# A change to a kernel

A Trainium2 kernel in raw Bass. Each change is traced through the code before it is run; then its result is given, and at the end why.

## The inputs

From the reference program:

~~~python
kernel_name = 'mk_seq_postln_d4_jaxref_r8_fc1d3a'
~~~

The reference program's inputs, by name, type and shape:

~~~text
L0_attn_x: float32 [4, 512, 128]
L0_attn_w_qkv: float32 [128, 384]
L0_attn_ln_w: float32 [128]
L0_attn_w_proj: float32 [128, 128]
L0_ffn_router_weight: float32 [16, 128]
L0_ffn_e_bias: float32 [16]
L0_ffn_gate_w: float32 [16, 64, 128]
L0_ffn_up_w: float32 [16, 64, 128]
L0_ffn_down_w: float32 [16, 128, 64]
L0_ffn_sh_gate_w: float32 [128, 128]
L0_ffn_sh_up_w: float32 [128, 128]
L0_ffn_sh_down_w: float32 [128, 128]
L1_attn_Wq: float32 [24, 128]
L1_attn_Wk: float32 [24, 128]
L1_attn_Wv: float32 [128, 128]
L1_attn_Wo: float32 [128, 128]
L1_attn_scale: float32 []
L1_ffn_w_g: float32 [128, 8]
L1_ffn_c_fc: float32 [8, 128, 512]
L1_ffn_c_proj: float32 [8, 512, 128]
L2_attn_w_aq: float32 [128, 8, 128]
L2_attn_w_ak: float32 [128, 8, 128]
L2_attn_w_av: float32 [128, 8, 128]
L2_attn_w_ao: float32 [8, 128, 128]
L2_ffn_positions: int32 [128]
L2_ffn_theta: float32 [32]
L2_ffn_gamma1: float32 [128]
L2_ffn_gamma2: float32 [128]
L2_ffn_q_w: float32 [128, 1024]
L2_ffn_q_b: float32 [1024]
L2_ffn_k_w: float32 [128, 1024]
L2_ffn_k_b: float32 [1024]
L2_ffn_v_w: float32 [128, 1024]
L2_ffn_v_b: float32 [1024]
L2_ffn_o_w: float32 [1024, 128]
L2_ffn_o_b: float32 [128]
L2_ffn_router_w: float32 [128, 31]
L2_ffn_router_b: float32 [31]
L2_ffn_sh_w1: float32 [128, 128]
L2_ffn_sh_b1: float32 [128]
L2_ffn_sh_w2: float32 [128, 128]
L2_ffn_sh_b2: float32 [128]
L2_ffn_re_w1: float32 [31, 128, 128]
L2_ffn_re_b1: float32 [31, 128]
L2_ffn_re_w2: float32 [31, 128, 128]
L2_ffn_re_b2: float32 [31, 128]
L3_attn_W_in: float32 [512, 128]
L3_attn_conv_w: float32 [256, 1, 4]
L3_attn_conv_b: float32 [256]
L3_attn_W_gates: float32 [512, 256]
L3_attn_b_gates: float32 [512]
L3_attn_forget_base: float32 [256]
L3_attn_W_out: float32 [128, 256]
L3_attn_gamma1: float32 [128]
L3_attn_gamma2: float32 [128]
L3_attn_W_grow: float32 [512, 128]
L3_attn_W_shrink: float32 [128, 256]
L3_ffn_task_ids: int32 [4]
L3_ffn_gw1: float32 [128, 256]
L3_ffn_gb1: float32 [256]
L3_ffn_gw2: float32 [256, 8]
L3_ffn_gb2: float32 [8]
L3_ffn_We1: float32 [8, 128, 256]
L3_ffn_be1: float32 [8, 256]
L3_ffn_We2: float32 [8, 256, 128]
L3_ffn_be2: float32 [8, 128]
L3_ffn_Ws1: float32 [128, 256]
L3_ffn_bs1: float32 [256]
L3_ffn_Ws2: float32 [256, 128]
L3_ffn_bs2: float32 [128]
~~~

## The kernel

This version passes the check below. Parts that the changes do not touch are left out, as marked.

~~~python
from contextlib import ExitStack
import numpy as np
import concourse.bass as bass
from concourse import mybir
F32 = mybir.dt.float32
BF16 = mybir.dt.bfloat16
U32 = mybir.dt.uint32
F32R = mybir.dt.float32r
ACT = mybir.ActivationFunctionType
ALU = mybir.AluOpType
AX = mybir.AxisListType
P = 128
B = 4
T = 512
N = B * T
NT = N // P
QT = T // P
# ... lines 18 to 23 left out
def cols(c, n=T):
    return bass.ds(c * n, n)
class Stage:
    def __init__(self, core, name):
        self.core, self.nc, self.name = core, core.nc, name
        self.ctx = ExitStack()
        self.sems = []
# ... lines 31 to 36 left out
    def sb(self, name, shape, dtype=F32):
        return self.ctx.enter_context(self.nc.sbuf_tensor(f"{self.name}_{name}", shape, dtype))
    def sem(self, name):
        self.sems.append(self.nc.alloc_semaphore(f"{self.name}_{name}"))
        return self.sems[-1]
class Steps:
    def __init__(self, engine, sem, base=0):
        self.engine, self.sem, self.base, self.n = engine, sem, base, 0
# ... lines 45 to 48 left out
class Ahead:
    def sync(self, sp):
        pass
    def tensor_early(self, pe):
        pass
    def tensor(self, pe, out_ready):
        pass
    def scalar(self, act):
        pass
    def vector(self, dve, b):
        pass
class Core:
    def __init__(self, nc, ctx, dram):
        self.nc, self.dram = nc, dram
        self.spent = []
        def sb(name, shape, dtype=F32):
            return ctx.enter_context(nc.sbuf_tensor(name, shape, dtype))
        self.x = sb("x_fm", [P, N])
        self.sum = sb("sum_fm", [P, N])
        self.psum = ctx.enter_context(nc.psum_tensor("psum", [P, 8, T], F32))
        self.ident = sb("ident", [P, P])
        self.mean_w = sb("mean_w", [P, P])
        self.center_w = sb("center_w", [P, P])
        self.eps = sb("eps", [P, 4])
        self.gammas = sb("gammas", [P, 2, 2])
# ... lines 74 to 76 left out
def recycle(core):
    core.nc.clear_and_free_semaphores(core.spent)
    core.nc.all_engine_barrier()
    core.spent = []
def keep_busy(core, pe, bank, n):
    for _ in range(n):
        core.nc.tensor.matmul(core.psum[:, bank, 0:T // 2], core.mean_w[:], core.rope_tables[:, 0, 0:T // 2], start=True, stop=True)
# ... lines 84 to 90 left out
    tables, scale = core.rope_tables, 64 ** -0.5
# ... lines 92 to 154 left out
    def __init__(self, core, st, name, src, dst, *, center, eps_col, gamma=None, src_ready=None, xc=(4, 5, 6, 7), var=(2, 3)):
        self.core, self.nc, self.src, self.dst, self.center, self.eps_col, self.gamma, self.src_ready = core, core.nc, src, dst, center, eps_col, gamma, src_ready
        self.sq, self.rs = (st.sb(f"{name}_{n}", [P, 2, T]) for n in ("sq", "rs"))
        self.centered, self.squared, self.var_ready, self.ln_ready, self.rs_ready, self.out_ready = (
            st.sem(f"{name}_{n}") for n in ("centered", "squared", "var_ready", "ln_ready", "rs_ready", "out_ready"))
        self.xc = [core.psum[:, k, :] for k in xc]
        self.var = [core.psum[:, var[b % len(var)], :] for b in range(B)]
        self.var_banks = len(var)
    def wait(self, engine, b):
        engine.wait_ge(self.out_ready, b + 1)
# ... lines 165 to 194 left out
    def scale(self, dve, b):
        dve.wait_ge(self.rs_ready, b + 1)
        if self.gamma is None:
            self.nc.vector.tensor_tensor(self.dst[:, cols(b)], self.x_in(b), self.rs[:, b % 2, :], ALU.mult).then_inc(self.out_ready, 1)
        else:
            self.nc.vector.scalar_tensor_tensor(self.dst[:, cols(b)], self.x_in(b), self.gamma, self.rs[:, b % 2, :], ALU.mult, ALU.mult).then_inc(self.out_ready, 1)
class Head:
    def __init__(self, core, first, second=None, ahead=None):
        self.core, self.first, self.second, self.ahead = core, first, second, ahead or Ahead()
        self.last = second or first
        self.wait = self.last.wait
    def sync(self, sp):
        self.ahead.sync(sp)
    def gpsimd(self, pool):
        if self.second is not None:
            for b in range(B):
                self.second.square(pool, self.core.nc.gpsimd, b)
# ... lines 212 to 259 left out
        head = Head(core, Norm(core, st, name, src, dst, center=True, eps_col=0), ahead=ahead)
# ... lines 261 to 274 left out
    def __init__(self, core, st):
        self.core, self.nc = core, core.nc
        self.out = core.dram["out"].rearrange("(t p) c -> p t c", p=P)
        self.xt = st.sb("x_tm", [P, NT, P])
        self.stats = st.sb("tail_stats", [P, NT, 6])
        self.mean_var = st.sb("tail_mean_var", [P, NT, 2])
        self.inverse, self.shift = (st.sb(f"tail_{n}", [P, NT]) for n in ("inverse", "shift"))
        self.tiles_ready, self.measured, self.gathered, self.log_ready, self.inverse_ready, self.shift_ready, self.stored = (
            st.sem(f"tail_{n}") for n in ("tiles_ready", "measured", "gathered", "log_ready", "inverse_ready", "shift_ready", "stored"))
        self.tiles_out = [st.sem(f"tail_{n}_out") for n in ("even", "odd")]
    def tensor(self, pe, added, count):
        for b in range(B):
            pe.wait_ge(added, count + b + 1)
            for t in range(b * QT, (b + 1) * QT):
                last = self.nc.tensor.transpose(self.core.psum[:, b, t % QT * P:(t % QT + 1) * P], self.core.sum[:, t * P:(t + 1) * P], self.core.ident[:])
            last.then_inc(self.tiles_ready, 1)
# ... lines 291 to 332 left out
    def sync(self, sp):
        for b in range(B):
            sp.wait_ge(self.tiles_out[b % 2], b // 2 + 1)
            sp.dma_start(self.out[:, b * QT:(b + 1) * QT, :], self.xt[:, b * QT:(b + 1) * QT, :]).then_inc(self.stored, 16)
        sp.wait_ge(self.stored, 16 * B)
class WindowFront(Ahead):
    def __init__(self, core, st):
        self.dram = core.dram
        self.wqkv = st.sb("wqkv", [P, 3 * P])
        self.wproj = st.sb("wproj", [P, P])
        self.vecs = st.sb("vecs", [P, 8])
        self.wmask = st.sb("wmask", [P, 32])
        self.loaded = st.sem("loaded")
    def sync(self, sp):
        sp.dma_start(self.wqkv[:], self.dram["l0_wqkv"]).then_inc(self.loaded, 16)
        sp.dma_start(self.wmask[:], self.dram["c_wmask"]).then_inc(self.loaded, 16)
        sp.dma_start(self.vecs[:, 0:1], self.dram["l0_lnw"]).then_inc(self.loaded, 16)
        sp.dma_start(self.vecs[:, 1:5], self.dram["c_headmask"]).then_inc(self.loaded, 16)
        sp.dma_start(self.wproj[:], self.dram["l0_wproj"]).then_inc(self.loaded, 16)
def window_attention(core):
    nc, dram = core.nc, core.dram
    G, HG, W = 4, 4, 4
# ... lines 355 to 532 left out
                def transpose(c, g):
                    dve.wait_ge(p_ready, G * c + g + 1)
                    nc.vector.transpose(p_t[:, g, :], p_sb[:, g, :]).then_inc(pt_ready, 1)
# ... lines 536 to 575 left out
AHEAD_ITEMS = 3
# ... lines 577 to 579 left out
        self.core, self.x, self.resid = core, x, resid
        self.act_func, self.n_slots, self.ring, self.tiles, self.glu = act_func, n_slots, ring, tiles, glu
        self.w_dram, self.gates_t, self.gates_dram = w_dram, gates_t, gates_dram
# ... lines 583 to 592 left out
        self.w_loaded = [st.sem(f"w{r}_loaded") for r in range(ring)]
# ... lines 594 to 618 left out
def experts(core, name, ex, tail=None):
    nc = core.nc
    up, tiles, ring, glu, n_slots = ex.up, ex.tiles, ex.ring, ex.glu, ex.n_slots
# ... lines 622 to 765 left out
                    return {} if ex.b1 is None else {"bias": ex.b1[:, s * tiles + t:s * tiles + t + 1]}
# ... lines 767 to 849 left out
        self.core, self.ex, self.x, self.n_experts = core, ex, x, n_experts
        self.KT = 2 if hid_dram is not None else 1
        self.rw = st.sb("rw", [P, self.KT, n_experts])
        self.bias = st.sb("bias", [P, n_experts])
# ... lines 854 to 867 left out
    def sync(self, sp):
        for to, of in self.loads:
            sp.dma_start(to, of).then_inc(self.loaded, 16)
        for s in range(self.ex.ring):
            self.ex.load_weights(sp, s)
    def tensor(self, pe, out_ready):
        if self.hw is None:
            pe.wait_ge(self.loaded, 16 * len(self.loads))
            for b in range(B):
                pe.wait_ge(out_ready, b + 1)
                for t in range(b * QT, (b + 1) * QT):
                    last = self.core.nc.tensor.matmul(self.logits[:, t, :], self.x[:, t * P:(t + 1) * P], self.rw[:, 0, :], start=True, stop=True)
            last.then_inc(self.logits_ready, 1)
# ... lines 881 to 883 left out
    rw, bias, logits, loaded, logits_ready, loads = front.rw, front.bias, front.logits, front.loaded, front.logits_ready, front.loads
# ... lines 885 to 1072 left out
def layer_norm(core, st, name, **places):
    recycle(core)
    return Norm(core, st, name, core.sum, core.x, center=True, eps_col=0, **places)
# ... lines 1076 to 1081 left out
        front = RouterFront(core, st, ex, x=core.x, w_dram=d["l0_router"], n_experts=16, bias_dram=d["l0_ebias"], table=([P, 2, 16], d["c_tri"]))
        head = Head(core, layer_norm(core, st, "n0a"), ahead=front)
        router(core, "r0", "sigmoid_groups", front, head, top=4, gates_t=gt, ex=ex)
        experts(core, "e0", ex)
class CapacityFront(Ahead):
    def __init__(self, core, st):
        self.core = core
# ... lines 1089 to 1114 left out
    def tensor(self, pe, out_ready):
        pe.wait_ge(self.consts_loaded, 4 * 16)
        for b in range(B):
            pe.wait_ge(out_ready, b + 1)
            for t in range(b * QT, (b + 1) * QT):
                last = self.core.nc.tensor.matmul(self.logits[:, t, :], self.core.x[:, t * P:(t + 1) * P], self.rw[:], start=True, stop=True)
        last.then_inc(self.logits_ready, 1)
def capacity_router(core, front, head, rows, slots, chosen):
    nc = core.nc
    E = EXPERTS
    with Stage(core, "r1") as st:
# ... lines 1126 to 1134 left out
        with nc.Block() as block:
# ... lines 1136 to 1139 left out
            def _(pool):
                pool.wait_ge(front.consts_loaded, 4 * 16)
                nc.gpsimd.tensor_copy(rows[:, :, :, P:P + 1].bitcast(U32), front.home[:].unsqueeze(3))
                for b in range(B):
                    pool.wait_ge(first_rows, b + 1)
                    tiles = slice(b * QT, (b + 1) * QT)
# ... lines 1146 to 1209 left out
def capacity_experts(core, front, rows, slots, chosen, w1_hi, w1_lo):
    nc, dram = core.nc, core.dram
    E = EXPERTS
    J = CAPACITY // P
    HALF = 3
# ... lines 1215 to 1218 left out
    with Stage(core, "e1") as st:
# ... lines 1220 to 1225 left out
        (sent_first, sent, turned, x_rounded, x_split, hid_psum, hid_ready, out_psum, out_ready, returned, joined) = (st.sem(n) for n in (
            "sent_first", "sent", "turned", "x_rounded", "x_split", "hid_psum", "hid_ready", "out_psum", "out_ready", "returned", "joined"))
        (all_rounded, all_split, shares_ready, weight_ready, weight_psum, weight_copied, all_hid_psum, all_hid_ready, all_out_psum, weighed, added) = (
            st.sem(n) for n in ("all_rounded", "all_split", "shares_ready", "weight_ready", "weight_psum", "weight_copied", "all_hid_psum",
                                "all_hid_ready", "all_out_psum", "weighed", "added"))
# ... lines 1231 to 1240 left out
        with nc.Block() as block:
# ... lines 1242 to 1253 left out
            def _(sp):
# ... lines 1255 to 1259 left out
                for b in range(B):
                    for k in range(2):
                        at = k * N + b * T
                        sp.dma_start(rows[:, b * QT:(b + 1) * QT, k, 0:P], dram["homes"][at:at + T].rearrange("(t p) c -> p t c", p=P)).then_inc(home_loaded[b], 16)
            @block.tensor
            def _(pe):
# ... lines 1266 to 1289 left out
                def turn(i):
                    e = others[i]
                    pe.wait_ge(got_loaded[e], 16)
                    if i > 0:
                        pe.wait_ge(x_split, 2 * i)
                    for j in range(J):
                        c, at = j // HALF, (j % HALF) * P
                        last = nc.tensor.transpose(x_bank[c][:, at:at + P], got[:, e, j, 0:P], core.ident[:])
                        if j in (HALF - 1, J - 1):
                            last.then_inc(turned, 1)
                def hidden(i, t):
# ... lines 1301 to 1303 left out
                    for c in range(2):
                        to, at = hid_bank(t, c), bass.ds(firsts[c], widths[c])
# ... lines 1306 to 1312 left out
                def output(i, c):
                    e = others[i]
                    pe.wait_ge(hid_ready, 2 * (i * HT + HT - 1) + c + 1)
                    tiles = range(HALF) if c == 0 else range(HALF, J)
# ... lines 1317 to 1397 left out
            def _(dve):
# ... lines 1399 to 1410 left out
                def split_x(i):
                    for c in range(2):
                        at = bass.ds(firsts[c], widths[c])
# ... lines 1414 to 1462 left out
        front = RouterFront(core, st, ex, x=core.x, w_dram=d["l3_router"], n_experts=8, bias_dram=d["l3_rbias"], hid_dram=d["l3_gw1"],
                            hid_bias_dram=d["l3_gb1"], more_loads=[(b1[:], d["l3_b1"]), (b2[:], d["l3_b2"])])
        head = Head(core, layer_norm(core, st, "n3a"), ahead=front)
        router(core, "r3", "softmax_top", front, head, top=2, gates_t=gt, ex=ex)
        experts(core, "e3", ex, StoreTail(core, st))
def rope_attention(core, name, front, head, *, x, heads):
    nc = core.nc
    G = 8
    NU = B * G
    RING = 5
    AHEAD = 2
    biased = front.v_bias is not None
    w, w_loaded, tables, tables_loaded, v_bias, o_bias = front.w, front.w_loaded, front.tables, front.tables_loaded, front.v_bias, front.o_bias
# ... lines 1476 to 1490 left out
    with Stage(core, name) as st:
# ... lines 1492 to 1506 left out
        raw_ready = [st.sem(f"{n}_raw_ready") for n in "qk"]
# ... lines 1508 to 1515 left out
        misc = [core.psum[:, RING + k, :] for k in range(2)]
# ... lines 1517 to 1519 left out
        with nc.Block() as block:
# ... lines 1521 to 1617 left out
                def transpose(K, h):
                    j, q = K * heads + h, order[K % QT]
                    pe.wait_ge(probs_ready, j + 1)
                    for k in range(q + 1):
                        last = nc.tensor.transpose(ring[j % RING][:, k * P:(k + 1) * P], probs[:, j % 4, k * P:(k + 1) * P], core.ident[:])
                    last.then_inc(pt_psum, 1)
# ... lines 1624 to 1704 left out
            def _(act):
                def unrotated(V, j):
# ... lines 1707 to 1711 left out
                    at = (j + 1) * qk_cols - 1
                    bias = {"bias": w[:, g, at:at + 1]} if biased else {}
                    nc.scalar.activation(raw[:, j, :], misc[j], ACT.Identity, **bias).then_inc(raw_ready[j], 1)
                def exponential(K):
# ... lines 1716 to 1718 left out
                    for j, h in step_items(K):
# ... lines 1720 to 1722 left out
                        nc.scalar.activation(probs[:, j % 4, 0:(q + 1) * P], ring[j % RING][:, 0:(q + 1) * P], ACT.Exp, scale=-1.0,
                                             bias=nmax[:, j % 8:j % 8 + 1], accum_out=rsum[:, U % 2, q, h:h + 1]).then_inc(probs_ready, 1)
# ... lines 1725 to 1769 left out
            def _(dve):
# ... lines 1771 to 1775 left out
                def copy_v(V):
# ... lines 1777 to 1780 left out
                    bias = v_bias[:, g * P:(g + 1) * P].unsqueeze(1).to_broadcast([P, QT, P])
# ... lines 1782 to 1847 left out
                for K in range(steps):
# ... lines 1849 to 1862 left out
                    if n == 1 and U + AHEAD < NU:
# ... lines 1864 to 1872 left out
                    if n == 2 and U >= 1:
                        normalise(U - 1)
# ... lines 1875 to 1881 stand in the diff
    RING = 5
    AHEAD = 3
    w, w_loaded, tables, tables_loaded = front.w, front.w_loaded, front.tables, front.tables_loaded
# ... lines 1885 to 1887 left out
    steps = NU * QT
# ... lines 1889 to 1891 left out
    def copies(K, on_dve):
        return sum((order[k % QT] in copy_on_dve) == on_dve for k in range(K + 1))
# ... lines 1894 to 1896 left out
        b, g = U // G, U % G
        return 8 * b + (4 if g < 4 else 8)
# ... lines 1899 to 1905 stand in the diff
        x_hi, x_lo = (st.sb(f"x_{n}", [P, N], F32R) for n in ("hi", "lo"))
        mask = st.sb("mask", [P, T])
# ... lines 1908 to 1911 left out
        swap_loaded = [st.sem(f"{n}_swapped") for n in "qk"]
        raw_ready = [st.sem(f"{n}_raw_ready") for n in "qk"]
# ... lines 1914 to 1924 stand in the diff
        with nc.Block() as block:
            @block.sync
            def _(sp):
                head.sync(sp)
                for V in range(NU):
                    for j in range(2):
                        sp.wait_ge(raw_ready[j], V + 1)
                        if V >= 1:
# ... lines 1933 to 1938 stand in the diff
                    for j, to in enumerate((qs, ks)):
                        pool.wait_ge(swap_loaded[j], (V + 1) * 32)
# ... lines 1941 to 1947 left out
                pool.wait_ge(tables_loaded, 16)
                for V in range(NU):
                    rotate(V)
            @block.tensor
            def _(pe):
                def project_q(V):
# ... lines 1954 to 1958 left out
                    if V > AHEAD:
                        pe.wait_ge(xw_ready, min(V + 1, blocks))
                    elif V == AHEAD:
                        pe.wait_ge(xw_ready, QT)
                    if V >= 1:
                        pe.wait_ge(raw_ready[0], V)
                    nc.tensor.matmul(misc[0], w_hi[:, g, 0, :], x_hi[:, cols(b)], start=True, stop=False)
                    nc.tensor.matmul(misc[0], w_lo[:, g, 0, :], x_hi[:, cols(b)], start=False, stop=False)
                    nc.tensor.matmul(misc[0], w_hi[:, g, 0, :], x_lo[:, cols(b)], start=False, stop=True).then_inc(proj_ready, 1)
                def project_k(V):
# ... lines 1969 to 1976 stand in the diff
                def prepare():
                    head.wait(pe, B - 1)
                    for k, bank in enumerate((ring[4], val)):
                        for g in range(4 * k, 4 * k + 4):
                            if g >= 1:
                                pe.wait_ge(w_loaded[g], 16)
                            last = nc.tensor.matmul(bank[:, g % 4 * P:(g % 4 + 1) * P], w[:, g, v_at:v_at + P], w[:, g, o_at:o_at + P], start=True, stop=True)
                        last.then_inc(prep_psum, 1)
                    for b in range(B):
                        for t in range(QT):
                            last = nc.tensor.transpose(ring[b][:, t * P:(t + 1) * P], x[:, b * T + t * P:b * T + (t + 1) * P], core.ident[:])
                        last.then_inc(prep_psum, 1)
                def block_bank(m):
                    return val if m in (0, 2) else misc[0]
                def head_block(m):
                    b, h, t = m // 8, m % 8 // 4, m % 4
                    to, at = block_bank(m), slice(b * T + t * P, b * T + (t + 1) * P)
                    if m == 0:
                        pe.wait_ge(wvo_split, 2)
                    elif m < QT:
                        pe.wait_ge(xw_ready, m - 1)
                    if to is not val:
                        pe.wait_ge(raw_ready[0], max(m, AHEAD))
                    nc.tensor.matmul(to, x_hi[:, at], wvo_hi[:, 4 * h:4 * h + 4, :].rearrange("p g d -> p (g d)"), start=True, stop=False)
                    nc.tensor.matmul(to, x_hi[:, at], wvo_lo[:, 4 * h:4 * h + 4, :].rearrange("p g d -> p (g d)"), start=False, stop=False)
                    nc.tensor.matmul(to, x_lo[:, at], wvo_hi[:, 4 * h:4 * h + 4, :].rearrange("p g d -> p (g d)"), start=False, stop=True).then_inc(xw_psum, 1)
# ... lines 2003 to 2015 left out
                def transpose(K):
                    q = order[K % QT]
                    pe.wait_ge(probs_ready, K + 1)
                    for k in range(q + 1):
                        last = nc.tensor.transpose(ring[K % RING][:, k * P:(k + 1) * P], probs[:, K % 4, k * P:(k + 1) * P], core.ident[:])
                    last.then_inc(pt_psum, 1)
                def values(U, queries):
                    g = U % G
                    if queries[0] == QT - 1:
                        pe.wait_ge(xw_ready, blocks_before(U))
                        if U >= 1:
                            pe.wait_ge(added, U)
                        pe.wait_ge(copied_dve, 2 * (U + 1))
                        pe.wait_ge(copied_act, 2 * (U + 1))
                    for q in queries:
                        for k in range(q + 1):
                            last = nc.tensor.matmul(val[:, q * P:(q + 1) * P], p_t[:, U % 2, k, q * P:(q + 1) * P], xw[:, k, g, :],
# ... lines 2033 to 2045 stand in the diff
                        head_block(0)
                    if n == 1:
# ... lines 2048 to 2053 left out
                            values(U - 1, (3,))
                    if n == 2:
                        if U == 0:
# ... lines 2057 to 2064 stand in the diff
                head.tensor(pe)
                keep_busy(core, pe, 6, 5)
                for V in range(AHEAD - 1):
# ... lines 2068 to 2070 left out
                pe.wait_ge(raw_ready[1], AHEAD - 1)
                keep_busy(core, pe, 6, 6)
# ... lines 2073 to 2075 left out
                for K in range(steps):
                    U, n = K // QT, K % QT
                    if K + 1 < steps:
                        scores(K + 1)
                    transpose(K)
# ... lines 2081 to 2088 stand in the diff
                def unrotated(V, j):
                    act.wait_ge(proj_ready, 2 * V + j + 1)
                    if V >= 1:
                        act.wait_ge(swap_loaded[j], V * 32)
                        act.wait_ge(cos_ready[j], V)
                    nc.scalar.activation(raw[:, j, :], misc[j], ACT.Identity).then_inc(raw_ready[j], 1)
                def exponential(K):
# ... lines 2096 to 2101 left out
                    nc.scalar.activation(probs[:, K % 4, 0:(q + 1) * P], ring[K % RING][:, 0:(q + 1) * P], ACT.Exp, scale=-1.0,
                                         bias=nmax[:, K % 8:K % 8 + 1], accum_out=rsum[:, U % 2, q:q + 1]).then_inc(probs_ready, 1)
                def copy_t(K):
                    U, q = K // QT, order[K % QT]
                    if q not in copy_on_dve:
                        act.wait_ge(pt_psum, K + 1)
                        if U >= 2:
                            act.wait_ge(values_done, U - 1)
                        nc.scalar.activation(p_t[:, U % 2, 0:q + 1, q * P:(q + 1) * P],
                                             ring[K % RING][:, 0:(q + 1) * P].rearrange("p (k n) -> p k n", n=P), ACT.Copy).then_inc(copied_act, 1)
                def copy_block(m):
                    b, h, t = m // 8, m % 8 // 4, m % 4
                    act.wait_ge(xw_psum, m + 1)
                    if b >= 1:
                        act.wait_ge(values_done, 8 * (b - 1) + 4 * (h + 1))
                    bank = val if m in (0, 2) else misc[0]
# ... lines 2118 to 2122 left out
                def round_x(b):
                    head.wait(act, b)
                    nc.scalar.activation(x_hi[:, cols(b)], x[:, cols(b)], ACT.Copy).then_inc(x_rounded, 1)
# ... lines 2126 to 2132 left out
                for k, bank in enumerate((ring[4], val)):
                    act.wait_ge(prep_psum, k + 1)
                    nc.scalar.activation(wvo_hi[:, 4 * k:4 * k + 4, :].rearrange("p g d -> p (g d)"), bank, ACT.Copy).then_inc(wvo_rounded, 1)
                for b in range(1, B, 2):
                    act.wait_ge(prep_psum, 2 + b + 1)
                    nc.scalar.activation(total[:, b, :, :].rearrange("p t d -> p (t d)"), ring[b], ACT.Copy).then_inc(total_set[1], 1)
                exponential(0)
                for K in range(steps):
# ... lines 2141 to 2144 left out
                    if n == 0 and U + AHEAD - 1 < NU:
# ... lines 2146 to 2150 left out
                    if n == 1 and U + AHEAD < G:
                        round_w(U + AHEAD)
                    if n == 1 and 1 <= U < B:
# ... lines 2154 to 2159 stand in the diff
                    dve.wait_ge(raw_ready[j], V + 1)
                    if V >= 1:
                        dve.wait_ge(qk_ready, 2 * V - 1 + j)
                    nc.vector.tensor_tensor(rot[:, j, :], raw[:, j, :], tables[:, 2 * j, :], ALU.mult).then_inc(cos_ready[j], 1)
                def maximum(K):
# ... lines 2165 to 2169 left out
                    nc.vector.tensor_tensor_reduce(s, s, mask[:, (QT - 1 - q) * P:], scale=-1.0, scalar=-SENT, op0=ALU.add, op1=ALU.min,
                                                   accum_out=nmax[:, K % 8:K % 8 + 1]).then_inc(max_ready, 1)
                def copy_t(K):
                    U, q = K // QT, order[K % QT]
                    if q in copy_on_dve:
                        dve.wait_ge(pt_psum, K + 1)
                        if U >= 2:
                            dve.wait_ge(values_done, U - 1)
                        nc.vector.tensor_copy(p_t[:, U % 2, 0:q + 1, q * P:(q + 1) * P],
                                              ring[K % RING][:, 0:(q + 1) * P].rearrange("p (k n) -> p k n", n=P)).then_inc(copied_dve, 1)
                def inverse_sums(U):
                    dve.wait_ge(probs_ready, QT * (U + 1))
                    if U >= 2:
                        dve.wait_ge(added, U - 1)
                    nc.vector.reciprocal(rinv[:, U % 2, :], rsum[:, U % 2, :]).then_inc(rinv_ready, 1)
                def normalise(U):
                    dve.wait_ge(values_done, U + 1)
# ... lines 2187 to 2190 left out
                    else:
                        dve.wait_ge(added, U)
                    for q in range(QT):
# ... lines 2194 to 2202 stand in the diff
                    nc.vector.tensor_tensor(w_lo[:, g, :, :], pair, w_hi[:, g, :, :].bitcast(F32), ALU.subtract).then_inc(w_split, 1)
# ... lines 2204 to 2209 stand in the diff
                head.vector(dve)
                dve.wait_ge(mask_set, 1)
# ... lines 2212 to 2214 left out
                dve.wait_ge(tables_loaded, 16)
# ... lines 2216 to 2218 left out
                for k, bank in enumerate((ring[4], val)):
                    dve.wait_ge(wvo_rounded, k + 1)
                    nc.vector.tensor_tensor(wvo_lo[:, 4 * k:4 * k + 4, :].rearrange("p g d -> p (g d)"), bank,
                                            wvo_hi[:, 4 * k:4 * k + 4, :].rearrange("p g d -> p (g d)").bitcast(F32), ALU.subtract).then_inc(wvo_split, 1)
                for b in range(0, B, 2):
                    dve.wait_ge(prep_psum, 2 + b + 1)
                    nc.vector.tensor_copy(total[:, b, :, :].rearrange("p t d -> p (t d)"), ring[b]).then_inc(total_set[0], 1)
                maximum(0)
                for K in range(steps):
# ... lines 2228 to 2233 left out
                    if n == 1 and U + AHEAD - 1 < NU:
# ... lines 2235 to 2237 left out
                        low_w(U + AHEAD)
                    if n == 1 and 1 <= U < B:
# ... lines 2240 to 2250 stand in the diff
        self.w_dram, self.table_dram, self.v_bias_dram, self.o_bias_dram = w_dram, table_dram, v_bias_dram, o_bias_dram
        qk_cols = P + 1 if biased else P
        self.w = st.sb(f"{name}_w", [P, self.G, 2 * qk_cols + 2 * P])
        self.tables = tables if tables is not None else st.sb(f"{name}_tables", [P, 4, T])
        self.v_bias = st.sb(f"{name}_v_bias", [P, self.G * P]) if biased else None
# ... lines 2256 to 2261 stand in the diff
            sp.dma_start(self.tables[:], self.table_dram).then_inc(self.tables_loaded, 16)
        if self.v_bias is not None:
            sp.dma_start(self.v_bias[:], self.v_bias_dram.partition_broadcast(P)).then_inc(self.tables_loaded, 16)
# ... lines 2265 to 2275 stand in the diff
        high = st.sb("high", [P, 4, T], BF16)
        rest = st.sb("rest", [P, 4, T])
# ... lines 2278 to 2282 left out
        def wait_parts(engine, n):
            engine.wait_ge((parts_dve, parts_pool)[n % 2], n // 2 + 1)
        with nc.Block() as block:
# ... lines 2286 to 2289 left out
            def _(pe):
                head.tensor(pe)
                pe.wait_ge(scores_loaded, 2 * 16)
                pe.wait_ge(head.ahead.scaled, 1)
                for n, (b, kind, g) in enumerate(items):
                    if kind == 0 and g == 0:
                        head.wait(pe, b)
# ... lines 2297 to 2301 left out
                    if kind == 1 and g == 1:
                        for t in range(QT):
                            at = b * T + t * P
# ... lines 2305 to 2309 left out
            def _(act):
                def high_of(n):
# ... lines 2312 to 2315 left out
                    bias = {"bias": part_cols[:, 4:5]} if kind == 1 else {}
                    nc.scalar.activation(high[:, n % 4, :], ps[n % 4], ACT.Identity, **bias).then_inc(high_ready, 1)
                def middle_of(n):
# ... lines 2319 to 2322 left out
                    nc.scalar.activation(middle[:, n % 4, :], rest[:, n % 4, :], ACT.Identity,
                                         scale=part_cols[:, 2 * kind + 1:2 * kind + 2]).then_inc(middle_ready, 1)
# ... lines 2325 to 2365 left out
def direction_attention(core, q_parts, k_parts, v_aug, w_out, sum_spread, out_loaded, following):
# ... lines 2367 to 2372 left out
    with Stage(core, "a1") as st:
# ... lines 2374 to 2403 left out
        with nc.Block() as block:
# ... lines 2405 to 2534 left out
            def _(act):
# ... lines 2536 to 2547 left out
                def inverse(U):
# ... lines 2549 to 2610 left out
class DirectionFront(Ahead):
    def __init__(self, core, st):
        self.core = core
        self.w_wide = st.sb("w_wide", [P, 2, 2, P])
        self.w_out = st.sb("w_out", [P, 2, P])
        self.sum_spread = st.sb("sum_spread", [P, P])
        self.wv = st.sb("wv", [P, P])
        self.part_cols = st.sb("part_cols", [P, 5])
        self.w3 = st.sb("w3", [24, 2, P])
        self.spread = st.sb("spread", [24, 2 * P])
        self.scale = st.sb("scale", [P, 1])
        self.loaded, self.scores_loaded, self.out_loaded, self.wide_psum, self.wide_ready, self.scaled = (st.sem(n) for n in (
            "loaded", "scores_loaded", "out_loaded", "wide_psum", "wide_ready", "scaled"))
    def sync(self, sp):
        dram = self.core.dram
        sp.dma_start(self.w3[:, 0, :], dram["l1_wq"]).then_inc(self.loaded, 16)
        sp.dma_start(self.w3[:, 1, :], dram["l1_wk"]).then_inc(self.loaded, 16)
        sp.dma_start(self.spread[:], dram["c_spread"]).then_inc(self.loaded, 16)
        sp.dma_start(self.scale[:], dram["l1_scale"].partition_broadcast(P)).then_inc(self.loaded, 16)
        sp.dma_start(self.wv[:], dram["l1_wv"]).then_inc(self.scores_loaded, 16)
        sp.dma_start(self.part_cols[:], dram["c_parts"]).then_inc(self.scores_loaded, 16)
        sp.dma_start(self.w_out[:], dram["l1_wout"]).then_inc(self.out_loaded, 16)
        sp.dma_start(self.sum_spread[:], dram["c_sumspread"]).then_inc(self.out_loaded, 16)
    def tensor_early(self, pe):
        core = self.core
# ... lines 2636 to 2638 left out
    def vector(self, dve, b):
        core, nc = self.core, self.core.nc
        if b == 0:
            dve.wait_ge(self.loaded, 4 * 16)
            dve.wait_ge(self.wide_psum, 2)
            for k in range(2):
                last = nc.vector.tensor_copy(self.w_wide[:, k, :, :].rearrange("p g r -> p (g r)"), core.psum[:, k, 0:2 * P])
            last.then_inc(self.wide_ready, 1)
        if b == 1:
            dve.wait_ge(self.wide_ready, 1)
            rows = self.w_wide[:, 0, :, :].rearrange("p g (h r) -> p (g h) r", r=32)[:, :, 0:24].rearrange("p h (m c) -> p h m c", c=4)
            nc.vector.tensor_scalar(rows[:, :, :, 0:3], rows[:, :, :, 0:3], self.scale[:], None, ALU.mult).then_inc(self.scaled, 1)
def attn1(core, following):
    with Stage(core, "a1w") as st:
        front = DirectionFront(core, st)
        q_parts, k_parts = (st.sb(n, [P, 2, N], BF16) for n in ("q_parts", "k_parts"))
        v_aug = st.sb("v_aug", [P, NT, 8, 32])
        with Stage(core, "n0f_") as sn:
            head = Head(core, layer_norm(core, sn, "n0f"), ahead=front)
            direction_scores(core, head, front.w_wide, front.wv, front.part_cols, q_parts, k_parts, v_aug, front.scores_loaded)
        direction_attention(core, q_parts, k_parts, v_aug, front.w_out, front.sum_spread, front.out_loaded, following)
def ffn2(core):
    nc, d = core.nc, core.dram
    with Stage(core, "f2") as st:
# ... lines 2663 to 2671 stand in the diff
        b1, b2 = st.sb("b1", [P, 32]), st.sb("b2", [32, P])
        ex = Experts(core, st, act_func=ACT.Gelu, x=an, resid=[an, core.sum, core.x], n_slots=32, ring=4, tiles=1, w_dram=d["l2_experts"], gates_t=gt,
                     gates_dram=d["gates"][2], b1=b1, b2_rows=b2, pool_lows=(3,))
        front = RouterFront(core, st, ex, x=an, w_dram=d["l2_router"], n_experts=31, bias_dram=d["l2_rbias"],
                            more_loads=[(b1[:], d["l2_b1"]), (b2[:], d["l2_b2"])])
        g2 = Norm(core, st, "g2", core.sum, an, center=False, eps_col=0, gamma=core.gammas[:, 0, 1:2])
        router(core, "r2", "softmax_top", front, Head(core, g2, ahead=front), top=3, gates_t=gt, ex=ex)
        experts(core, "e2", ex)
class HawkFront(Ahead):
    def __init__(self, core, st):
        d = core.dram
        C, K = 2, 4
# ... lines 2684 to 2687 left out
        self.cols = st.sb("cols", [P, 8])
# ... lines 2689 to 2694 left out
    def sync(self, sp):
        for to, of in self.loads:
            sp.dma_start(to[:], of).then_inc(self.loaded, 16)
def hawk(core):
    with Stage(core, "h3") as st:
        xn = st.sb("xn", [P, N])
        x2 = st.sb("x2", [P, N])
        front = HawkFront(core, st)
# ... lines 2703 to 2705 left out
def recurrence(core, front, head, xn, x2):
    nc = core.nc
    K = 4
    C = 2
    with Stage(core, "rc") as st:
# ... lines 2711 to 2714 left out
        gate, xc, alpha, inp, beta, h = (st.sb(n, [P, B, C, T]) for n in ("gate", "xc", "alpha", "inp", "beta", "h"))
# ... lines 2716 to 2724 left out
        z_ready, m_gate_ready, prod_ready, m_out_ready, both_ready, sum_done = (st.sem(n) for n in (
# ... lines 2726 to 2730 left out
        with nc.Block() as block:
# ... lines 2732 to 2885 left out
            def _(dve):
# ... lines 2887 to 2958 left out
                g4.scale(dve, 1)
                add_out(3)
                g4.scale(dve, 2)
                g4.scale(dve, 3)
# ... lines 2963 to 2967 left out
def build_program(nc, dram):
    with ExitStack() as ctx:
        core = Core(nc, ctx, dram)
        window_attention(core)
        ffn0(core)
        with Stage(core, "f1w") as st:
# ... lines 2974 to 2980 stand in the diff
def arrays(i):
    f = np.float32
    d = {}
    c = np.ascontiguousarray
    eye = np.eye(128, dtype=f)
    idx = np.arange(128)
# ... lines 2987 to 2993 stand in the diff
    d["c_home"] = (N * np.arange(2)[None, None, :] + 128 * np.arange(NT)[None, :, None] + idx[:, None, None]).astype(f)
    d["c_headmask"] = ((idx[:, None] % 32) // 8 == np.arange(4)[None, :]).astype(f)
# ... lines 2996 to 3012 left out
        return np.concatenate([w1, w2], axis=2)
# ... lines 3014 to 3039 left out
        for at in range(32 * h, 32 * h + 24, 4):
# ... lines 3041 to 3077 left out
def kernel(**inputs):
# ... lines 3079 to 3084 left out
    dram = {name: nc.dram_tensor(f"in_{name}", a.shape, mybir.dt.from_np(a.dtype), kind="ExternalInput").ap() for name, a in laid.items()}
    dram["gates"] = nc.dram_tensor("gates", (4, 32, N), F32, kind="Internal").ap()
    dram["slots"] = nc.dram_tensor("slots", (EXPERTS * CAPACITY, ROW), F32, kind="Internal").ap()
    dram["homes"] = nc.dram_tensor("homes", (2 * N, P), F32, kind="Internal").ap()
    dram["out"] = nc.dram_tensor("out_tokens", (N, P), F32, kind="ExternalOutput").ap()
# ... lines 3090 to 3092 left out
~~~

## The check

Each version is built for the chip and then run in the instruction-level simulator with its race detector on. The run must end, and the outputs must be finite and agree with the reference within bounds. A version can fail by a data race, a semaphore race, a deadlock, NaN or inf, wrong values, a read of memory that it has not written, or a refusal by the build. The simulator fills memory that was never written with NaN and refuses most reads of bytes that still belong to an earlier tile.

## Change 1, to the kernel above

~~~diff
--- before.py
+++ after.py
@@ -1875,7 +1875,71 @@
                 inverse_sums(NU - 1)
                 normalise(NU - 1)
                 add_out(B - 1)
-def token_attention(core, name, front, head, *, x):
+class TokenNorm:
+    def __init__(self, core, st, name, gamma, plain, scaled):
+        self.core, self.nc, self.gamma, self.plain, self.scaled = core, core.nc, gamma, plain, scaled
+        self.stats = st.sb(f"{name}_stats", [P, QT, 6])
+        self.mean_var = st.sb(f"{name}_mean_var", [P, QT, 2])
+        self.inverse = st.sb(f"{name}_inverse", [P, 2, QT])
+        self.out = st.sb(f"{name}_out", [P, 2, QT, P])
+        self.measured, self.gathered, self.logs_ready, self.inverse_ready, self.scaled_ready, self.turned, self.plain_out, self.scaled_out = (
+            st.sem(f"{name}_{n}") for n in ("measured", "gathered", "logs_ready", "inverse_ready", "scaled_ready", "turned", "plain_out", "scaled_out"))
+    def statistics(self, dve, b, tiles, tokens):
+        if b >= 1:
+            dve.wait_ge(self.gathered, b)
+        for t in tiles:
+            self.nc.vector.bn_stats(self.stats[:, t, :], tokens[:, t, :]).then_inc(self.measured, 1)
+    def gather(self, dve, b):
+        dve.wait_ge(self.measured, QT * (b + 1))
+        if b >= 1:
+            dve.wait_ge(self.scaled_ready, 2 * QT * b)
+            dve.wait_ge(self.logs_ready, 2 * b)
+        for t in range(QT):
+            last = self.nc.vector.bn_aggr(self.mean_var[:, t, :], self.stats[:, t, :])
+        last.then_inc(self.gathered, 1)
+    def invert(self, act, b):
+        act.wait_ge(self.gathered, b + 1)
+        if b >= 1:
+            act.wait_ge(self.scaled_ready, 2 * QT * b)
+        var = self.mean_var[:, :, 1]
+        self.nc.scalar.activation(self.inverse[:, 0, :], var, ACT.Ln, bias=self.core.eps[:, 0:1]).then_inc(self.logs_ready, 1)
+        self.nc.scalar.activation(self.inverse[:, 1, :], var, ACT.Ln, scale=1.0 + 1e-5, bias=self.core.eps[:, 3:4]).then_inc(self.logs_ready, 1)
+        act.wait_ge(self.logs_ready, 2 * b + 2)
+        self.nc.scalar.activation(self.inverse[:], self.inverse[:], ACT.Exp, scale=-0.5).then_inc(self.inverse_ready, 1)
+    def scale(self, dve, b, k, tiles, tokens):
+        dve.wait_ge(self.inverse_ready, b + 1)
+        if b >= 1:
+            dve.wait_ge(self.turned, 2 * (b - 1) + k + 1)
+        for t in tiles:
+            self.nc.vector.tensor_scalar(self.out[:, k, t, :], tokens[:, t, :], self.mean_var[:, t, 0:1], self.inverse[:, k, t:t + 1],
+                                         ALU.subtract, ALU.mult).then_inc(self.scaled_ready, 1)
+    def turn(self, pe, b, k, bank):
+        pe.wait_ge(self.scaled_ready, QT * (2 * b + k + 1))
+        for t in range(QT):
+            last = self.nc.tensor.transpose(bank[:, t * P:(t + 1) * P], self.out[:, k, t, :], self.core.ident[:])
+        last.then_inc(self.turned, 1)
+    def copy_plain(self, act, b, bank):
+        act.wait_ge(self.turned, 2 * b + 1)
+        self.nc.scalar.activation(self.plain[:, cols(b)], bank, ACT.Copy).then_inc(self.plain_out, 1)
+    def copy_scaled(self, act, b, bank):
+        act.wait_ge(self.turned, 2 * b + 2)
+        self.nc.scalar.activation(self.scaled[:, cols(b)], bank, ACT.Copy, scale=self.gamma).then_inc(self.scaled_out, 1)
+class Ready:
+    def __init__(self, ahead):
+        self.ahead = ahead
+    def wait(self, engine, b):
+        pass
+    def sync(self, sp):
+        self.ahead.sync(sp)
+    def gpsimd(self, pool):
+        pass
+    def tensor(self, pe):
+        pass
+    def scalar(self, act):
+        self.ahead.scalar(act)
+    def vector(self, dve):
+        pass
+def token_attention(core, name, front, head, *, x, gamma, scaled, following):
     nc = core.nc
     G = 8
     NU = B * G
@@ -1899,7 +1963,7 @@
     with Stage(core, name) as st:
         raw, swapped, rot = (st.sb(n, [P, 2, T]) for n in ("raw", "swapped", "rot"))
         qs, ks = (st.sb(n, [P, 3, T]) for n in "qk")
-        total = st.sb("total", [P, B, QT, P])
+        total = core.sum[:].rearrange("p (b t d) -> p b t d", b=B, t=QT)
         xw = st.sb("xw", [P, QT, G, P])
         wvo_hi, wvo_lo = (st.sb(f"wvo_{n}", [P, G, P], F32R) for n in ("hi", "lo"))
         w_hi, w_lo = (st.sb(f"w_{n}", [P, G, 2, P], F32R) for n in ("hi", "lo"))
@@ -1914,11 +1978,12 @@
         cos_ready = [st.sem(f"{n}_cos_ready") for n in "qk"]
         (w_rounded, w_split, x_rounded, x_split, wvo_rounded, wvo_split, mask_zeroed, mask_set, proj_ready, prep_psum, sin_ready, qk_ready,
          s_ready, max_ready, probs_ready, pt_psum, copied_dve, copied_act, rinv_ready, xw_psum, xw_ready, values_done, added,
-         turned, sum_done) = (st.sem(n) for n in (
+         ) = (st.sem(n) for n in (
              "w_rounded", "w_split", "x_rounded", "x_split", "wvo_rounded", "wvo_split", "mask_zeroed", "mask_set", "proj_ready", "prep_psum",
              "sin_ready", "qk_ready", "s_ready", "max_ready", "probs_ready", "pt_psum", "copied_dve", "copied_act", "rinv_ready",
-             "xw_psum", "xw_ready", "values_done", "added", "turned", "sum_done"))
+             "xw_psum", "xw_ready", "values_done", "added"))
         total_set = [st.sem(f"{n}_total_set") for n in ("even", "odd")]
+        norm = TokenNorm(core, st, "norm", gamma, x, scaled)
         ring = [core.psum[:, k, :] for k in range(RING)]
         misc = [core.psum[:, RING + k, :] for k in range(2)]
         val = core.psum[:, 7, :]
@@ -1933,6 +1998,10 @@
                             sp.wait_ge(qk_ready, 2 * V - 1 + j)
                         for lo, hi in halves:
                             sp.dma_start(swapped[hi:hi + half, j, :], raw[lo:lo + half, j, :]).then_inc(swap_loaded[j], 16)
+                    if 1 <= V <= G:
+                        following.sync_head(sp, V - 1)
+                    if V == G + 1:
+                        following.sync_rest(sp)
             @block.gpsimd
             def _(pool):
                 def rotate(V):
@@ -1969,8 +2038,11 @@
                     b, g = V // G, V % G
                     if V >= 1:
                         pe.wait_ge(raw_ready[1], V)
-                    if V - AHEAD > G:
-                        pe.wait_ge(sum_done, (V - AHEAD - 1) // G)
+                    U = V - AHEAD
+                    if U - 6 >= G:
+                        pe.wait_ge(norm.scaled_out, (U - 6) // G)
+                    if U - 4 >= G:
+                        pe.wait_ge(norm.plain_out, (U - 4) // G)
                     nc.tensor.matmul(misc[1], w_hi[:, g, 1, :], x_hi[:, cols(b)], start=True, stop=False)
                     nc.tensor.matmul(misc[1], w_lo[:, g, 1, :], x_hi[:, cols(b)], start=False, stop=False)
                     nc.tensor.matmul(misc[1], w_hi[:, g, 1, :], x_lo[:, cols(b)], start=False, stop=True).then_inc(proj_ready, 1)
@@ -2033,13 +2105,6 @@
                                                     start=k == 0, stop=k == q)
                     if queries[-1] == 0:
                         last.then_inc(values_done, 1)
-                def turn_back(b):
-                    pe.wait_ge(added, G * (b + 1))
-                    if b + 1 < B:
-                        pe.wait_ge(raw_ready[1], G * (b + 1) + 1 + AHEAD)
-                    for t in range(QT):
-                        last = nc.tensor.transpose(misc[1][:, t * P:(t + 1) * P], total[:, b, t, :], core.ident[:])
-                    last.then_inc(turned, 1)
                 def between(U, n):
                     V = U + AHEAD
                     if n == 0 and U == 0:
@@ -2057,8 +2122,10 @@
                             head_block(3)
                         else:
                             values(U - 1, (2, 1, 0))
-                        if U > 1 and U % G == 1:
-                            turn_back(U // G - 1)
+                        for k in range(2):
+                            if U > G and U % G == 4 + 2 * k:
+                                pe.wait_ge(raw_ready[1], min(U + AHEAD, NU))
+                                norm.turn(pe, U // G - 1, k, misc[1])
                     if n == 3 and V < NU:
                         project_q(V)
                         project_k(V)
@@ -2081,8 +2148,9 @@
                     between(U, n)
                 for n in range(QT - 1):
                     between(NU, n)
-                keep_busy(core, pe, 0, 8)
-                turn_back(B - 1)
+                keep_busy(core, pe, 0, 20)
+                for k in range(2):
+                    norm.turn(pe, B - 1, k, misc[k])
                 keep_busy(core, pe, 0, 3)
             @block.scalar
             def _(act):
@@ -2154,6 +2222,15 @@
                         round_x(U)
                     if n == 2 and U >= 1 and block_of(U) < blocks:
                         copy_block(block_of(U))
+                    if n == 2 and U > G and U % G == 2:
+                        norm.invert(act, U // G - 1)
+                    if n == 3 and U > G and U % G == 4:
+                        norm.copy_plain(act, U // G - 1, misc[1])
+                    if n == 3 and U > G and U % G == 6:
+                        norm.copy_scaled(act, U // G - 1, misc[1])
+                norm.invert(act, B - 1)
+                norm.copy_plain(act, B - 1, misc[0])
+                norm.copy_scaled(act, B - 1, misc[1])
             @block.vector
             def _(dve):
                 def cosine(V, j):
@@ -2194,9 +2271,6 @@
                         last = nc.vector.scalar_tensor_tensor(total[:, b, q, :], val[:, q * P:(q + 1) * P], rinv[:, U % 2, q:q + 1], total[:, b, q, :],
                                                               ALU.mult, ALU.add)
                     last.then_inc(added, 1)
-                def sum_out(b):
-                    dve.wait_ge(turned, b + 1)
-                    nc.vector.tensor_copy(core.sum[:, cols(b)], misc[1]).then_inc(sum_done, 1)
                 def low_w(g):
                     dve.wait_ge(w_rounded, g + 1)
                     pair = w[:, g, 0:2 * P].rearrange("p (j n) -> p j n", j=2)
@@ -2204,6 +2278,20 @@
                 def low_x(b):
                     dve.wait_ge(x_rounded, b + 1)
                     nc.vector.tensor_tensor(x_lo[:, cols(b)], x[:, cols(b)], x_hi[:, cols(b)].bitcast(F32), ALU.subtract).then_inc(x_split, 1)
+                def norm_share(b, u, n):
+                    tokens = total[:, b, :, :]
+                    if u == 1 and n == 0:
+                        dve.wait_ge(added, G * (b + 1))
+                    if u == 1 and n in (0, 3):
+                        norm.statistics(dve, b, (0,) if n == 0 else (1,), tokens)
+                    if u == 2 and n == 0:
+                        norm.statistics(dve, b, (2, 3), tokens)
+                    if u == 2 and n == 1:
+                        norm.gather(dve, b)
+                    for k in range(2):
+                        at = [(2 * k + 2, 3), (2 * k + 3, 0), (2 * k + 3, 3), (2 * k + 4, 0)]
+                        if (u, n) in at:
+                            norm.scale(dve, b, k, (at.index((u, n)),), tokens)
                 nc.vector.memset(mask[:], 0.0).then_inc(mask_zeroed, 1)
                 dve.wait_ge(mask_zeroed, 1)
                 nc.vector.tensor_copy(mask[:, T - P:T], core.maskb[:]).then_inc(mask_set, 1)
@@ -2240,11 +2328,15 @@
                         low_x(U)
                     if n == 2 and U >= 1:
                         normalise(U - 1)
-                    if n == 3 and U > 1 and U % G == 1:
-                        sum_out(U // G - 1)
+                    if U > G:
+                        norm_share(U // G - 1, U % G, n)
                 inverse_sums(NU - 1)
                 normalise(NU - 1)
-                sum_out(B - 1)
+                dve.wait_ge(added, NU)
+                norm.statistics(dve, B - 1, range(QT), total[:, B - 1, :, :])
+                norm.gather(dve, B - 1)
+                for k in range(2):
+                    norm.scale(dve, B - 1, k, range(QT), total[:, B - 1, :, :])
 class RopeFront(Ahead):
     def __init__(self, core, st, name, *, w_dram, biased, tables=None, table_dram=None, v_bias_dram=None, o_bias_dram=None):
         self.G = 8
@@ -2256,6 +2348,11 @@
         self.o_bias = st.sb(f"{name}_o_bias", [P, 1]) if biased else None
         self.w_loaded = [st.sem(f"{name}_w{g}_loaded") for g in range(self.G)]
         self.tables_loaded = st.sem(f"{name}_tables_loaded")
+    def sync_head(self, sp, g):
+        sp.dma_start(self.w[:, g, :], self.w_dram[g]).then_inc(self.w_loaded[g], 16)
+    def sync_rest(self, sp):
+        sp.dma_start(self.v_bias[:], self.v_bias_dram.partition_broadcast(P)).then_inc(self.tables_loaded, 16)
+        sp.dma_start(self.o_bias[:], self.o_bias_dram).then_inc(self.tables_loaded, 16)
     def sync(self, sp):
         sp.dma_start(self.w[:, 0, :], self.w_dram[0]).then_inc(self.w_loaded[0], 16)
         if self.table_dram is not None:
@@ -2265,11 +2362,11 @@
             sp.dma_start(self.o_bias[:], self.o_bias_dram).then_inc(self.tables_loaded, 16)
         for g in range(1, self.G):
             sp.dma_start(self.w[:, g, :], self.w_dram[g]).then_inc(self.w_loaded[g], 16)
-def attn2(core):
+def attn2(core, scaled, following):
     with Stage(core, "a2f") as st:
         front = RopeFront(core, st, "a2", w_dram=core.dram["l2_heads"], biased=False, table_dram=core.dram["c_rope2"])
         head = Head(core, layer_norm(core, st, "n1f", xc=(5, 3, 4, 7), var=(0, 1)), ahead=front)
-        token_attention(core, "a2", front, head, x=core.x)
+        token_attention(core, "a2", front, head, x=core.x, gamma=core.gammas[:, 0, 0:1], scaled=scaled, following=following)
 def direction_scores(core, head, w_wide, wv, part_cols, q_parts, k_parts, v_aug, scores_loaded):
     nc = core.nc
     with Stage(core, "a1p") as st:
@@ -2663,9 +2760,9 @@
         xn = st.sb("xn", [P, N])
         with Stage(core, "h2f") as sh:
             rope = RopeFront(core, sh, "h2", w_dram=d["l2f_heads"], biased=True, tables=core.rope_tables, v_bias_dram=d["l2_vb"], o_bias_dram=d["l2_ob"])
-            after_a2 = layer_norm(core, sh, "n2a", xc=(5, 3, 4, 7), var=(0, 1))
-            g1 = Norm(core, sh, "g1", core.x, xn, center=False, eps_col=0, gamma=core.gammas[:, 0, 0:1], src_ready=after_a2.out_ready, var=(5, 3, 4, 7))
-            rope_attention(core, "h2", rope, Head(core, after_a2, g1, rope), x=xn, heads=2)
+            attn2(core, xn, rope)
+            recycle(core)
+            rope_attention(core, "h2", rope, Ready(Ahead()), x=xn, heads=2)
         recycle(core)
         an = st.sb("an", [P, N])
         gt = st.sb("gates_t", [32, N])
@@ -2974,7 +3071,6 @@
             experts_front = CapacityFront(core, st)
             attn1(core, experts_front)
             ffn1(core, experts_front)
-        attn2(core)
         ffn2(core)
         hawk(core)
         ffn3(core)
@@ -2987,7 +3083,7 @@
     d["c_ident"] = eye
     d["c_mean_w"] = np.full((128, 128), 1 / 128, f)
     d["c_center_w"] = (eye - f(1 / 128)).astype(f)
-    d["c_eps"] = np.tile(np.array([1e-5, 1e-6, 0, 0], f), (128, 1))
+    d["c_eps"] = np.tile(np.array([1e-5, 1e-6, 0, 1e-10], f), (128, 1))
     d["c_mask"] = np.where(idx[None, :] > idx[:, None], f(-1e30), f(0)).astype(f)
     d["c_counts"] = np.stack([(idx[:, None] <= idx[None, :]).astype(f), np.ones((128, 128), f)], axis=1)
     d["c_slotbase"] = np.tile((CAPACITY * np.arange(EXPERTS) - 1 - NO_SLOT).astype(f), (128, 1))
~~~

### Trace

**Step 1. Hunks in order.**
- New `TokenNorm`: four SBUF buffers, eight semaphores. New `Ready`: a head that waits for nothing.
- `total` becomes a view of `core.sum`. `turned` and `sum_done` go.
- SP: `following.sync_head` at V=1..8, `sync_rest` at V=9.
- PE: `project_k` gets new waits for `misc[1]` (bank 6). `turn_back` goes; `norm.turn` comes at U%8 = 4 and 6. The final turns use banks 5 and 6, and `keep_busy` on bank 0 grows.
- ACT: `invert`, `copy_plain`, `copy_scaled`. DVE: `sum_out` goes, `norm_share` comes.
- `RopeFront` gains two methods. `attn2` moves inside `ffn2`. `n2a` and `g1` go. `c_eps` column 3 becomes 1e-10.

**Step 2. Is the algebra right?** The old pair was a centred norm with 1e-5, then an uncentred one with 1e-5 and gamma. After the first, the mean square is var/(var+1e-5). Adding 1e-5 and multiplying by (var+1e-5) gives var(1+1e-5)+1e-10. The code has `scale=1.0 + 1e-5, bias=self.core.eps[:, 3:4]` and Exp with -0.5, so row k=1 of `inverse` is the product of both factors. `copy_scaled` applies `core.gammas[:, 0, 0:1]`, the gamma that `g1` had, on the channel axis after the transpose. The values agree. No printed line reads `eps` column 3 as zero.

**Step 3. Space while `attn2` runs.** Newly live are `xn` 8192, h2 weights 8·514·4 = 16448, `v_bias` 4096 and `norm` about 4260, less `total` 8192. The printed or inferable sizes:
- h2 front and `xn`: 28740.
- a2 weights 16384 and tables 8192; n1f 8192.
- raw, swapped, rot 12288; qs, ks 12288; `xw` 16384; `wvo` 8192; `w_hi`/`w_lo` 16384; `x_hi`/`x_lo` 16384; mask 2048; probs 8192; `p_t` 16384.
- Core: x and sum 16384, rope tables 8192, small constants about 2 KiB; `norm` 4260.

This gives about 201 KB in decimal, against about 208 KiB, which the Trainium skill's SBUF page gives as usable. More than 5 KiB remains. Probs, `p_t` and a few small buffers are declared in left-out lines.

**Step 4. `total` over `core.sum`.** Can it be overwritten while n1f still reads it? The writes of `total` wait `prep_psum` at least 3, and `prepare` opens with `head.wait(pe, B - 1)`, after all four norm outputs. Closed. The view has 4·4·128 = 2048 columns, matching N.

**Step 5. `plain` is `x`, the attention's own input.** Printed reads of `x` are `prepare`, `round_x(b)` and `low_x(b)`, the last two by U=3. `copy_plain(0)` is at U=12 and waits `turned`, behind PE and DVE work that follows those reads. Later projections use `x_hi` and `x_lo`. No overlap.

**Step 6. Norm counts on DVE and ACT, b=0.** U=9, n=0: `added` ≥ 8; `normalise(7)` was emitted at U=8, n=2. Statistics of tile 0 there, tile 1 at U=9 n=3, tiles 2 and 3 at U=10 n=0: `measured` = 4. `gather` at U=10 n=1 waits 4. ACT `invert` at U=10 n=2 waits `gathered` ≥ 1; the Exp waits `logs_ready` ≥ 2. DVE scales k=0 at U=10 n=3, U=11 n=0, U=11 n=3 and U=12 n=0: `scaled_ready` = 4. For k=1 it is U=12 n=3 to U=14 n=0: 8.

For b=1, `gather` at U=18 waits `scaled_ready` ≥ 8 and `logs_ready` ≥ 2, guarding `mean_var`; `invert` waits 8, guarding `inverse`; `scale` waits `turned` ≥ 1 then 2, guarding `out`. `statistics` waits `gathered` ≥ 1 before reusing `stats`. Each reuse has its line.

**Step 7. PE turns and bank 6.** U=12, n=2: `raw_ready[1]` ≥ 15. `project_k(14)` ran at U=11 n=3, and ACT empties V=14 at U=12 n=0. `turn` waits `scaled_ready` ≥ 4, reached at U=12 n=0. The next writer, `project_k(15)` at U=12 n=3, has local U=12, 12-4=8, so `plain_out` ≥ 1. At U=14, 14-6=8: `scaled_out` ≥ 1 before `project_k(17)`. At U=20: `plain_out` ≥ 2 and `scaled_out` ≥ 1. At U=28: `plain_out` ≥ 3, with V=31. U=30 has no projection, and its turn waits min(33, 32) = 32, all raw copies. `between(32, n)` has 32%8 = 0, so there is no stray turn.

**Step 8. Can ACT and PE wait on each other at U=12, n=3?** PE issues `scores(52)` and `transpose(51)` before `project_k(15)` blocks. ACT needs `max_ready` for step 52, which follows from those scores, and `pt_psum` 52, which follows from that transpose. Then `copy_plain` needs `turned` 1, already issued at n=2. ACT proceeds and PE is released.

The DVE wait on `inverse_ready` at U=10 n=3 needs ACT at n=2, whose `copy_block` needs a PE block whose emission point is left out. The printed PE waits there lead back to earlier DVE work, with no visible cycle.

**Step 9. The tail.** Does PE's turn into bank 6 await `copy_scaled(2)` at U=30? There is no direct `scaled_out` wait. It waits `scaled_ready` ≥ 32; those scales wait `inverse_ready` ≥ 4, from `invert(3)`, later in ACT's queue than that copy. The Trainium skill calls ScalarE's queue strict FIFO, and the Exp waits on `logs_ready` besides. The same chain covers bank 5, last read by `unrotated(31, 0)` or a block copy. `scale(3, k)` waits `turned` ≥ 5+k, due at U=28 and U=30. For `keep_busy` on bank 0, K=125 is the last user, and `values(31)` waited for both copy counters.

**Step 10. The prefetch.** `sync_head` covers g=0..7; `sync_rest` gives `tables_loaded` 32, as the old `sync` did with no table DMA. The h2 buffers are allocated before `layer_norm` in `attn2` calls `recycle`, whose barrier precedes the new DMAs. Stage `h2f` is still open at the second `recycle`, so its semaphores should not be among those spent; `Stage`'s exit is left out. `Ready(Ahead())` issues no second load. That barrier also orders the writes of `xn` before h2 reads it, which makes the empty `wait` sound.

**Step 11. Operands.** `tensor_scalar` has two fp32 [P,1] scalars in SBUF. Transposes write fp32 PSUM. ACT reads PSUM into SBUF. `ACT.Copy` takes a per-partition `scale`; printed lines pair such a scale only with Identity. The Trainium skill describes scale as an immediate or pointer for ACTIVATE, and mentions only that Copy gets its own operand handling. It states no refusal, so a small doubt remains.

What `rope_attention` adds into `core.sum` is left out; that buffer now holds token-major data on entry. Its `x=xn` parameter suggests the residual comes from there, but no printed line settles it.

**Step 12. Weighing.** No fault was met. The riskiest new access is the shared bank 6, closed by `pe.wait_ge(norm.plain_out, (U - 4) // G)` and its `scaled_out` partner, and at the tail through `inverse_ready`. The remaining doubts are the left-out users of `core.sum` and the Copy scale. The forecast is a pass.

Verdict before the run: it passes the check (chance of passing: 79 in 100).

### Result

The version passed the check.

## Why change 1 passed

A near version deadlocked:

~~~text
DeadlockException: Deadlock detected!
simulate(): machine quiescent with 5 timeline(s) still parked — deadlock:
  The program has branches, so an instruction said to be still to come may never run.
  Core 0: PE is stuck at I-8393 (EventSemaphore, just before kernel.py:1919): a2_k_raw_ready (Sem114) is 32 and must be >= 33. Everything found on this core that adds to it has run; ACT I-9462 (Activation, kernel.py:2162) is the last in program order.
[cut]
~~~

From that version to this one:

~~~diff
--- before.py
+++ after.py
@@ -2125,5 +2125,5 @@
                         for k in range(2):
                             if U > G and U % G == 4 + 2 * k:
-                                pe.wait_ge(raw_ready[1], U + AHEAD)
+                                pe.wait_ge(raw_ready[1], min(U + AHEAD, NU))
                                 norm.turn(pe, U // G - 1, k, misc[1])
                     if n == 3 and V < NU:
@@ -2289,12 +2289,8 @@
                     if u == 2 and n == 1:
                         norm.gather(dve, b)
-                    if u == 3 and n in (0, 3):
-                        norm.scale(dve, b, 0, (0,) if n == 0 else (1,), tokens)
-                    if u == 4 and n in (0, 1):
-                        norm.scale(dve, b, 0, (2 + n,), tokens)
-                    if u == 5 and n in (0, 3):
-                        norm.scale(dve, b, 1, (0,) if n == 0 else (1,), tokens)
-                    if u == 6 and n in (0, 1):
-                        norm.scale(dve, b, 1, (2 + n,), tokens)
+                    for k in range(2):
+                        at = [(2 * k + 2, 3), (2 * k + 3, 0), (2 * k + 3, 3), (2 * k + 4, 0)]
+                        if (u, n) in at:
+                            norm.scale(dve, b, k, (at.index((u, n)),), tokens)
                 nc.vector.memset(mask[:], 0.0).then_inc(mask_zeroed, 1)
                 dve.wait_ge(mask_zeroed, 1)
~~~

Bank 6, `misc[1]`, now carries both the K projections and the norm's transposes. The rule that decides the case is in the code: `raw_ready[1]` rises once per projection, so with `NU` = 32 it never passes 32, and no wait may ask for more.

The turns run at U%8 = 4 and 6 for U above 8: U = 12, 14, 20, 22, 28 and 30, asking with `AHEAD` = 3 for 15, 17, 23, 25, 31 and 33. Only the last exceeds the total. `min(U + AHEAD, NU)` makes it 32, which still means that every K projection has been copied out of the bank.

The near version waits for plain `U + AHEAD`. Its message names PE stuck with `a2_k_raw_ready` at 32, needing 33, with every increment already run, which is exactly the wait at U = 30.

The capped wait also keeps the bank safe. `project_k(31)`, at U = 28, waits `plain_out` ≥ 3, so `copy_plain(2)` has finished with bank 6; 32 raw copies then show that the last projection was read out before the turn at U = 30 writes. The final turn into bank 6 waits `scaled_ready` ≥ 32, which follows `inverse_ready` ≥ 4 and so `copy_scaled(2)`.

The trace in hindsight. The forecast was right. Step 7 decided it: it evaluated "min(33, 32) = 32" at U = 30 and noted that this covers all raw copies, which is the very wait that parked the near version. Steps 3, 5, 8, 10 and 11 leaned in part on left-out lines: buffers declared unseen, other reads of `x`, the block emission order, `Stage`'s exit, and what `rope_attention` adds into `core.sum`. The pass settles, for this check, the doubts about space, that sum, and the per-partition `scale` with `ACT.Copy` as far as the build and simulator go; a chip run was not run.

To carry over. When a wait's threshold is a loop index plus a lookahead, evaluate it at the last trip and compare it with the total number of increments; where it is capped, check that the capped value still orders the reuse of the bank.
